# Output stores split by tile half with a new store count, plus reordering of the score matmuls and the Gelu table probe in the steady loop

A Trainium2 kernel in raw Bass, reviewed for correctness before it was run.

## The reference

~~~python
import numpy as np
import jax
import jax.numpy as jnp
def _softmax(x, axis=-1):
    return jax.nn.softmax(x, axis=axis)
def _gelu(x):
    return jax.nn.gelu(x, approximate=True)
def _silu(x):
    return jax.nn.silu(x)
def _sigmoid(x):
    return jax.nn.sigmoid(x)
def _layernorm(x, axis=-1, eps=1e-5):
    m = jnp.mean(x, axis=axis, keepdims=True)
    v = jnp.var(x, axis=axis, keepdims=True)
    return (x - m) / jnp.sqrt(v + eps)
def _scatter_add(tgt, idx, src, axis=0):
    return tgt.at[idx].add(src)
def _segment_sum(src, seg, n):
    return jax.ops.segment_sum(src, seg, n)
kernel_name = 'mk_conv_seq_d1_conv_nhwc128_78db3b'
def setup_inputs(seed: int = 0):
    np.random.seed(seed)
    _w = jnp.asarray
    def _rec_inputs():
        import jax
        import jax.numpy as jnp
        _gk = jax.random.key(seed)
        x = -0.0003957 + 1 * jax.random.normal(jax.random.fold_in(_gk, 1), (32, 56, 56, 128), jnp.float32)
        return x
    x = _rec_inputs()
    def _L0_conv_setup():
        import jax, jax.numpy as jnp
        import numpy as np
        B, H, W, C = (32, 56, 56, 128)
        WS, SS, NH = (7, 3, 4)
        HD = C // NH
        N = WS * WS
        NW = H // WS * (W // WS)
        def _rel_index():
            coords = np.stack(np.meshgrid(np.arange(WS), np.arange(WS), indexing='ij'))
            coords = coords.reshape(2, -1)
            rel = coords[:, :, None] - coords[:, None, :]
            rel = rel.transpose(1, 2, 0) + WS - 1
            rel[:, :, 0] *= 2 * WS - 1
            return rel.sum(-1)
        REL_IDX = jnp.asarray(_rel_index())
        def _attn_mask():
            img = np.zeros((H, W))
            cnt = 0
            for h in (slice(0, -WS), slice(-WS, -SS), slice(-SS, None)):
                for w in (slice(0, -WS), slice(-WS, -SS), slice(-SS, None)):
                    img[h, w] = cnt
                    cnt += 1
            mw = img.reshape(H // WS, WS, W // WS, WS).transpose(0, 2, 1, 3).reshape(-1, N)
            diff = mw[:, None, :] - mw[:, :, None]
            return jnp.asarray(np.where(diff != 0, -100.0, 0.0).astype(np.float32))
        MASK = _attn_mask()
        def _ln(x, g, b):
            mu = x.mean(-1, keepdims=True)
            var = x.var(-1, keepdims=True)
            return (x - mu) * jax.lax.rsqrt(var + 1e-05) * g + b
        def _win_part(x):
            x = x.reshape(B, H // WS, WS, W // WS, WS, C)
            return x.transpose(0, 1, 3, 2, 4, 5).reshape(-1, N, C)
        def _win_rev(w):
            x = w.reshape(B, H // WS, W // WS, WS, WS, C)
            return x.transpose(0, 1, 3, 2, 4, 5).reshape(B, H, W, C)
        key = jax.random.key(seed)
        ks = jax.random.split(key, 8)
        s = 0.02
        f = lambda k, shp: jax.random.normal(k, shp, jnp.float32) * s
        return {'x': jax.random.normal(ks[0], (B, H, W, C), jnp.float32), 'g1': jnp.ones((C,), jnp.float32), 'b1': jnp.zeros((C,), jnp.float32), 'w_qkv': f(ks[1], (C, 3 * C)), 'b_qkv': jnp.zeros((3 * C,), jnp.float32), 'w_proj': f(ks[2], (C, C)), 'b_proj': jnp.zeros((C,), jnp.float32), 'rel_table': f(ks[3], ((2 * WS - 1) ** 2, NH)), 'g2': jnp.ones((C,), jnp.float32), 'b2': jnp.zeros((C,), jnp.float32), 'w_fc1': f(ks[4], (C, 4 * C)), 'b_fc1': jnp.zeros((4 * C,), jnp.float32), 'w_fc2': f(ks[5], (4 * C, C)), 'b_fc2': jnp.zeros((C,), jnp.float32)}
    _L0_conv_all = _L0_conv_setup()
    _L0_conv_in = {k: v for k, v in _L0_conv_all.items() if k in ('g1', 'b1', 'w_qkv', 'b_qkv', 'w_proj', 'b_proj', 'rel_table', 'g2', 'b2', 'w_fc1', 'b_fc1', 'w_fc2', 'b_fc2', )}
    del _L0_conv_all
    return {
        "x": x,
        "L0_conv_g1": _L0_conv_in["g1"],
        "L0_conv_b1": _L0_conv_in["b1"],
        "L0_conv_w_qkv": _L0_conv_in["w_qkv"],
        "L0_conv_b_qkv": _L0_conv_in["b_qkv"],
        "L0_conv_w_proj": _L0_conv_in["w_proj"],
        "L0_conv_b_proj": _L0_conv_in["b_proj"],
        "L0_conv_rel_table": _L0_conv_in["rel_table"],
        "L0_conv_g2": _L0_conv_in["g2"],
        "L0_conv_b2": _L0_conv_in["b2"],
        "L0_conv_w_fc1": _L0_conv_in["w_fc1"],
        "L0_conv_b_fc1": _L0_conv_in["b_fc1"],
        "L0_conv_w_fc2": _L0_conv_in["w_fc2"],
        "L0_conv_b_fc2": _L0_conv_in["b_fc2"],
    }
def reference(x, L0_conv_g1, L0_conv_b1, L0_conv_w_qkv, L0_conv_b_qkv, L0_conv_w_proj, L0_conv_b_proj, L0_conv_rel_table, L0_conv_g2, L0_conv_b2, L0_conv_w_fc1, L0_conv_b_fc1, L0_conv_w_fc2, L0_conv_b_fc2):
    import jax
    import jax.numpy as jnp
    def _L0_conv_ref(x, g1, b1, w_qkv, b_qkv, w_proj, b_proj, rel_table, g2, b2, w_fc1, b_fc1, w_fc2, b_fc2):
        import jax, jax.numpy as jnp
        import numpy as np
        B, H, W, C = (32, 56, 56, 128)
        WS, SS, NH = (7, 3, 4)
        HD = C // NH
        N = WS * WS
        NW = H // WS * (W // WS)
        def _rel_index():
            coords = np.stack(np.meshgrid(np.arange(WS), np.arange(WS), indexing='ij'))
            coords = coords.reshape(2, -1)
            rel = coords[:, :, None] - coords[:, None, :]
            rel = rel.transpose(1, 2, 0) + WS - 1
            rel[:, :, 0] *= 2 * WS - 1
            return rel.sum(-1)
        REL_IDX = jnp.asarray(_rel_index())
        def _attn_mask():
            img = np.zeros((H, W))
            cnt = 0
            for h in (slice(0, -WS), slice(-WS, -SS), slice(-SS, None)):
                for w in (slice(0, -WS), slice(-WS, -SS), slice(-SS, None)):
                    img[h, w] = cnt
                    cnt += 1
            mw = img.reshape(H // WS, WS, W // WS, WS).transpose(0, 2, 1, 3).reshape(-1, N)
            diff = mw[:, None, :] - mw[:, :, None]
            return jnp.asarray(np.where(diff != 0, -100.0, 0.0).astype(np.float32))
        MASK = _attn_mask()
        def _ln(x, g, b):
            mu = x.mean(-1, keepdims=True)
            var = x.var(-1, keepdims=True)
            return (x - mu) * jax.lax.rsqrt(var + 1e-05) * g + b
        def _win_part(x):
            x = x.reshape(B, H // WS, WS, W // WS, WS, C)
            return x.transpose(0, 1, 3, 2, 4, 5).reshape(-1, N, C)
        def _win_rev(w):
            x = w.reshape(B, H // WS, W // WS, WS, WS, C)
            return x.transpose(0, 1, 3, 2, 4, 5).reshape(B, H, W, C)
        shortcut = x
        h = _ln(x, g1, b1)
        h = jnp.roll(h, (-SS, -SS), axis=(1, 2))
        xw = _win_part(h)
        qkv = xw @ w_qkv + b_qkv
        q, k, v = [t.reshape(-1, N, NH, HD).transpose(0, 2, 1, 3) for t in jnp.split(qkv, 3, axis=-1)]
        attn = jnp.einsum('whnd,whmd->whnm', q * HD ** (-0.5), k)
        bias = rel_table[REL_IDX].transpose(2, 0, 1)
        attn = attn + bias[None]
        attn = attn.reshape(B, NW, NH, N, N) + MASK[None, :, None]
        attn = jax.nn.softmax(attn.reshape(-1, NH, N, N), axis=-1)
        out = jnp.einsum('whnm,whmd->whnd', attn, v)
        out = out.transpose(0, 2, 1, 3).reshape(-1, N, C) @ w_proj + b_proj
        h = _win_rev(out)
        h = jnp.roll(h, (SS, SS), axis=(1, 2))
        x = shortcut + h
        h2 = _ln(x, g2, b2)
        h2 = jax.nn.gelu(h2 @ w_fc1 + b_fc1, approximate=False) @ w_fc2 + b_fc2
        return x + h2
    def _gn(v, G=32, eps=1e-5):
        B_, H_, W_, C_ = v.shape
        g = v.reshape(B_, H_, W_, G, C_ // G)
        m = jnp.mean(g, axis=(1, 2, 4), keepdims=True)
        s = jnp.var(g, axis=(1, 2, 4), keepdims=True)
        return ((g - m) / jnp.sqrt(s + eps)).reshape(v.shape)
    def _ln_c(v, eps=1e-6):
        m = jnp.mean(v, axis=-1, keepdims=True)
        s = jnp.var(v, axis=-1, keepdims=True)
        return (v - m) / jnp.sqrt(s + eps)
    def _ln_t(v, eps=1e-5):
        m = jnp.mean(v, axis=-1, keepdims=True)
        s = jnp.var(v, axis=-1, keepdims=True)
        return (v - m) / jnp.sqrt(s + eps)
    def _to_tokens(v):
        B_, H_, W_, C_ = v.shape
        return v.reshape(B_, H_ * W_, C_)
    def _from_tokens(t, like):
        return t.reshape(like.shape)
    x = _L0_conv_ref(x, L0_conv_g1, L0_conv_b1, L0_conv_w_qkv, L0_conv_b_qkv, L0_conv_w_proj, L0_conv_b_proj, L0_conv_rel_table, L0_conv_g2, L0_conv_b2, L0_conv_w_fc1, L0_conv_b_fc1, L0_conv_w_fc2, L0_conv_b_fc2)
    return x
_drawn_inputs = setup_inputs
def setup_inputs(seed=0):
    import zlib
    import numpy as np
    out = dict(_drawn_inputs(seed))
    spreads = {'L0_conv_g1': (1.0, 0.6),
     'L0_conv_b1': (0.0, 0.8),
     'L0_conv_b_qkv': (0.0, 0.411),
     'L0_conv_b_proj': (0.0, 0.1),
     'L0_conv_g2': (1.0, 0.6),
     'L0_conv_b2': (0.0, 0.8),
     'L0_conv_b_fc1': (0.0, 0.323),
     'L0_conv_b_fc2': (0.0, 0.1)}
    factors = {'L0_conv_w_qkv': 5.636, 'L0_conv_rel_table': 27.231}
    for name, (base, spread) in spreads.items():
        noise = np.random.default_rng([zlib.crc32(name.encode()), seed]).standard_normal(out[name].shape)
        drawn = base * np.exp(spread * noise) if base else spread * noise
        out[name] = jnp.asarray(drawn.astype(out[name].dtype))
    for name, factor in factors.items():
        out[name] = (out[name] * factor).astype(out[name].dtype)
    return out
~~~

## The kernel before

This version passed the check below.

Parts that the change does not touch are left out, as marked.

~~~python
from contextlib import ExitStack
import numpy as np
import concourse.bass as bass
from concourse import mybir
F32 = mybir.dt.float32
F32R = mybir.dt.float32r
ALU = mybir.AluOpType
ACT = mybir.ActivationFunctionType
AX_X = mybir.AxisListType.X
ROWS = COLS = 56
C = 128
HEADS = 4
HD = C // HEADS
WIN = 7
SHIFT = 3
N = WIN * WIN
HIDDEN = 4 * C
CHUNKS = HIDDEN // C
WINDOWS = COLS // WIN
PAIRS = WINDOWS // 2
HALF = 64
BANDS = 2
BAND = WINDOWS * N
STEP_ROWS = BANDS * WIN
STEPS = ROWS // STEP_ROWS
TOK = BANDS * COLS
TILES = WIN
STEP = TILES * TOK
IMG = ROWS * COLS
FIRST = 4
HALVES = ((0, FIRST), (FIRST, TILES))
ROLLED = ((SHIFT, 0, 48), (SHIFT + 48, 48, COLS - SHIFT - 48), (0, COLS - SHIFT, SHIFT))
LOADS = [2 * len(ROLLED), 2 * len(ROLLED), 2 * len(ROLLED), 3 * len(ROLLED)]
SCALE = float(HD) ** -0.5
EPS = 1e-5
def wait(eng, sem, value):
    if value > 0:
        eng.wait_ge(sem, value)
def swin_block(nc, x, g1, b1, w_qkv, b_qkv, w_proj, b_proj, rel_slices, g2, b2, w_fc1, b_fc1, w_fc2,
               b_fc2, mask, out):
    images = x.shape[0]
    steps = images * STEPS
    def upto(k):
        return min(k, steps - 1) + 1
    with ExitStack() as ctx:
        def sb(name, shape, dt=F32):
            return ctx.enter_context(nc.sbuf_tensor(name, shape, dt))
        def sem(name):
            return ctx.enter_context(nc.semaphore(name))
        x_in = sb("x_in", [TOK, STEPS, TILES, C])
        stream = sb("stream", [TOK, STEPS, TILES, C])
        xn1 = sb("xn1", [TOK, TILES, C])
        xn2 = sb("xn2", [TOK, TILES, C])
        raw1 = sb("raw1", [TOK, TILES, 6])
        raw2 = sb("raw2", [TOK, TILES, 6])
        part1 = sb("part1", [TOK, 4, TILES])
        part2 = sb("part2", [TOK, 4, TILES])
# ... lines 58 to 109 left out
        psum = ctx.enter_context(nc.psum_tensor("psum", [128, 8, 512], F32))
        S_BANK, QKVO_BANK, TOK_BANK = 0, 4, 6
        QKV_PREP_BANK, PREP_BANK = 2, 3
# ... lines 113 to 138 left out
        x_loaded = [sem(f"x_loaded{i}") for i in range(STEPS)]
        out_stored = [sem(f"out_stored{i}") for i in range(STEPS)]
        def sems(name, n=2):
            return [sem(f"{name}{i}") for i in range(n)]
        raw1_done = sem("raw1_done")
        parts1_done = sem("parts1_done")
# ... lines 145 to 183 left out
        exp_done = sems("exp_done")
        probsT_copied = sems("probsT_copied")
        x2T_copied = sems("x2T_copied")
        gelu_loaded = sem("gelu_loaded")
        gelu_done = sems("gelu_done", BANDS * CHUNKS)
        V_BANK, Q_BANK, K_BANK = (1, 1), (1, 0), (0, 0)
        def qkvo_psum(bank):
            return psum[:, QKVO_BANK + bank, :]
        def o_psum(band, parity):
            return psum[:, QKVO_BANK + parity, band * PAIRS * N:(band + 1) * PAIRS * N]
        def scores_psum(band):
            return psum[:, S_BANK + 2 * band:S_BANK + 2 * band + 2, 0:BAND]
        def tok_psum(h):
            return psum[:, TOK_BANK + h % 2, :]
        def v_copy(band):
            rows = HALF + N
            return (vs[0:rows, band, :, :].rearrange("m a c -> m (a c)"),
                    qkvo_psum(V_BANK[band])[0:rows, :])
        def token_pieces(s, dram, img, tile, lo=0, hi=WIN, bands=(0, 1)):
            pieces = []
            for band in bands:
                row = STEP_ROWS * s + WIN * band + SHIFT
                whole = min(WIN, ROWS - row)
                for first, t0, t1 in ((row, 0, whole), (0, whole, WIN)):
                    first += max(lo - t0, 0)
                    t0, t1 = max(t0, lo), min(t1, hi)
                    if t0 < t1:
                        rows = dram[img, first * COLS:(first + t1 - t0) * COLS, :].rearrange("(t p) c -> p t c", p=COLS)
                        for col, p, n in ROLLED:
                            p += COLS * band
                            pieces.append((rows[col:col + n, :, :], tile[p:p + n, t0:t1, :]))
            assert (lo, hi) != (0, WIN) or len(pieces) == LOADS[s]
            return pieces
        def dma_count(s, img):
            return img * (16 * LOADS[s]) + 16 * LOADS[s]
        def store_last(eng, h, bands):
            eng.wait_ge(out_added[h], steps)
            for dst, src in token_pieces(STEPS - 1, out, images - 1, stream[:, STEPS - 1, :, :], *HALVES[h], bands):
                eng.dma_start(dst, src).then_inc(out_stored[STEPS - 1], 16)
        def load_rel(eng, half):
            eng.wait_ge(rel_cleared, 1)
            for ni in range(WIN):
                p, i0 = HALF * half + WIN * ni, WIN - 1 - ni
                eng.dma_start(rel[p:p + WIN, :, :],
                              rel_slices[:, half, :, i0:i0 + WIN, :].rearrange("q h i j -> q h (i j)")).then_inc(rel_loaded, 16)
        block = ctx.enter_context(nc.Block())
        @block.sync
        def _(sp):
            def load(img, s):
                for src, dst in token_pieces(s, x, img, x_in[:, s, :, :]):
                    sp.dma_start(dst, src).then_inc(x_loaded[s], 16)
            def store(img, s):
                for dst, src in token_pieces(s, out, img, stream[:, s, :, :]):
                    sp.dma_start(dst, src).then_inc(out_stored[s], 16)
            load(0, 0)
            load(0, 1)
            for dst, src in ((wproj[:, :], w_proj), (brow_proj_in[:, :], b_proj.to_broadcast([TOK, C]))):
                sp.dma_start(dst, src).then_inc(proj_loaded, 16)
            sp.dma_start(mask_sb[:, :, :, :], mask).then_inc(mask_loaded, 16)
            load_rel(sp, 0)
            for s in range(2, STEPS):
                load(0, s)
            for n in range(steps + 1):
                if n + STEPS < steps:
                    wait(sp, x_biased, upto(n))
                    wait(sp, xn1_ready[0], upto(n))
                    wait(sp, xn1_ready[1], upto(n))
                    load((n + STEPS) // STEPS, n % STEPS)
                if n >= 2:
                    wait(sp, out_added[0], upto(n - 2))
                    wait(sp, out_added[1], upto(n - 2))
                    store((n - 2) // STEPS, (n - 2) % STEPS)
            store_last(sp, 1, (0,))
            store_last(sp, 0, (0,))
            for s in range(STEPS - 1):
                sp.wait_ge(out_stored[s], dma_count(s, images - 1))
            sp.wait_ge(out_stored[STEPS - 1], dma_count(STEPS - 1, images - 2) + 16 * 4 * len(ROLLED))
        @block.gpsimd
        def _(pool):
            pool.memset(ident[:, :], 0.0).then_inc(ident_zeroed, 1)
            pool.wait_ge(ident_zeroed, 1)
            pool.affine_select(out=ident[:, :], in_=ident[:, :], compare_op=ALU.not_equal, fill=1.0, base=0,
                               pattern=[[-1, 128]], channel_multiplier=1).then_inc(ident_ready, 1)
            pool.memset(minus_half[:, :], -0.5).then_inc(minus_half_ready, 1)
            pool.wait_ge(minus_half_ready, 1)
            pool.memset(xT[:, :, :, :, N:HALF].rearrange("c s b w n -> c (s b w) n"), 0.0).then_inc(xT_cleared, 1)
            def normalise_probs(band):
                p = probs[:, band, :, :, 0:N].rearrange("p f w m -> p (f w) m")
                r = row_inv[:, band, :, :].rearrange("p f w -> p (f w)")
                pool.tensor_tensor(p, p, r.unsqueeze(2).to_broadcast([128, 2 * WINDOWS, N]),
                                   ALU.mult).then_inc(probs_normed[band], 1)
            def power(rstd, ve, ready):
                pool.tensor_tensor(rstd[:, :], ve[:, :], minus_half[:, :], ALU.pow).then_inc(ready, 1)
            def add_row(k, src, row, ready):
                pool.tensor_tensor(stream[:, k % STEPS, :, :], src[:, k % STEPS, :, :],
                                   row[:, :].unsqueeze(1).to_broadcast([TOK, TILES, C]), ALU.add).then_inc(ready, 1)
            pool.wait_ge(var1_ready, 1)
            power(rstd1, ve1, rstd1_ready)
            pool.wait_ge(var1_ready, 2)
            power(rstd1, ve1, rstd1_ready)
            pool.wait_ge(var1_ready, 3)
# ... lines 285 to 308 left out
            power(rstd1, ve1, rstd1_ready)
            pool.wait_ge(var2_ready, 2)
            power(rstd2, ve2, rstd2_ready)
            pool.wait_ge(inv_ready[0], 3)
            normalise_probs(0)
            pool.wait_ge(inv_ready[1], 3)
            normalise_probs(1)
            pool.wait_ge(xn2_ready[0], 2)
            add_row(1, stream, brow_fc2, x1_biased)
            pool.wait_ge(var1_ready, 6)
            power(rstd1, ve1, rstd1_ready)
            pool.wait_ge(var2_ready, 3)
            power(rstd2, ve2, rstd2_ready)
            pool.wait_ge(inv_ready[0], 4)
            normalise_probs(0)
            pool.wait_ge(inv_ready[1], 4)
            normalise_probs(1)
            pool.wait_ge(x_loaded[(3) % STEPS], dma_count((3) % STEPS, (3) // STEPS))
            add_row(3, x_in, brow_proj, x_biased)
            pool.wait_ge(var1_ready, 7)
            power(rstd1, ve1, rstd1_ready)
            for n in range(4, steps - 4):
                add_row(n - 2, stream, brow_fc2, x1_biased)
                pool.wait_ge(x_loaded[n % STEPS], dma_count(n % STEPS, n // STEPS))
                pool.wait_ge(out_stored[n % STEPS], dma_count(n % STEPS, n // STEPS - 1))
                add_row(n, x_in, brow_proj, x_biased)
                pool.wait_ge(var2_ready, n)
                power(rstd2, ve2, rstd2_ready)
                pool.wait_ge(inv_ready[0], n + 1)
                normalise_probs(0)
                pool.wait_ge(inv_ready[1], n + 1)
                normalise_probs(1)
                pool.wait_ge(var1_ready, n + 4)
                power(rstd1, ve1, rstd1_ready)
            add_row(steps - 6, stream, brow_fc2, x1_biased)
            pool.wait_ge(x_loaded[(steps - 4) % STEPS], dma_count((steps - 4) % STEPS, (steps - 4) // STEPS))
            pool.wait_ge(out_stored[(steps - 4) % STEPS], dma_count((steps - 4) % STEPS, (steps - 4) // STEPS - 1))
            add_row(steps - 4, x_in, brow_proj, x_biased)
            pool.wait_ge(var2_ready, steps - 4)
            power(rstd2, ve2, rstd2_ready)
            pool.wait_ge(inv_ready[0], steps - 3)
            normalise_probs(0)
            pool.wait_ge(inv_ready[1], steps - 3)
            normalise_probs(1)
            pool.wait_ge(x_loaded[(steps - 3) % STEPS], dma_count((steps - 3) % STEPS, (steps - 3) // STEPS))
            pool.wait_ge(out_stored[(steps - 3) % STEPS], dma_count((steps - 3) % STEPS, (steps - 3) // STEPS - 1))
            add_row(steps - 3, x_in, brow_proj, x_biased)
            pool.wait_ge(var1_ready, steps)
            power(rstd1, ve1, rstd1_ready)
            add_row(steps - 5, stream, brow_fc2, x1_biased)
            pool.wait_ge(var2_ready, steps - 3)
            power(rstd2, ve2, rstd2_ready)
            pool.wait_ge(xn2_ready[0], steps - 3)
            add_row(steps - 4, stream, brow_fc2, x1_biased)
            pool.wait_ge(inv_ready[0], steps - 2)
            normalise_probs(0)
            pool.wait_ge(inv_ready[1], steps - 2)
            normalise_probs(1)
            pool.wait_ge(x_loaded[(steps - 2) % STEPS], dma_count((steps - 2) % STEPS, (steps - 2) // STEPS))
            pool.wait_ge(out_stored[(steps - 2) % STEPS], dma_count((steps - 2) % STEPS, (steps - 2) // STEPS - 1))
            add_row(steps - 2, x_in, brow_proj, x_biased)
            pool.wait_ge(x_loaded[(steps - 1) % STEPS], dma_count((steps - 1) % STEPS, (steps - 1) // STEPS))
            pool.wait_ge(out_stored[(steps - 1) % STEPS], dma_count((steps - 1) % STEPS, (steps - 1) // STEPS - 1))
            pool.wait_ge(out_added[1], steps - 4)
            add_row(steps - 1, x_in, brow_proj, x_biased)
            pool.wait_ge(var2_ready, steps - 2)
            power(rstd2, ve2, rstd2_ready)
            pool.wait_ge(inv_ready[1], steps - 1)
            normalise_probs(1)
            pool.wait_ge(inv_ready[0], steps - 1)
            normalise_probs(0)
            pool.wait_ge(xn2_ready[1], steps - 2)
            add_row(steps - 3, stream, brow_fc2, x1_biased)
            pool.wait_ge(var2_ready, steps - 1)
            power(rstd2, ve2, rstd2_ready)
            pool.wait_ge(xn2_ready[1], steps - 1)
            add_row(steps - 2, stream, brow_fc2, x1_biased)
            pool.wait_ge(inv_ready[0], steps)
            normalise_probs(0)
            pool.wait_ge(inv_ready[1], steps)
            normalise_probs(1)
            pool.wait_ge(var2_ready, steps)
            power(rstd2, ve2, rstd2_ready)
            pool.wait_ge(xn2_ready[1], steps)
            add_row(steps - 1, stream, brow_fc2, x1_biased)
        @block.scalar
        def _(act):
            for dst, src in ((vecs[:, 0:1], g1), (vecs[:, 1:2], b1), (wqkv[:, :], w_qkv), (bqkv[:, :], b_qkv)):
                act.dma_start(dst, src).then_inc(front_loaded, 16)
            load_rel(act, 1)
            for dst, src in ((wfc1_raw[:, :], w_fc1), (vecs[:, 2:3], g2), (vecs[:, 3:4], b2), (bfc1[:, :], b_fc1),
                             (wfc2[:, :, :], w_fc2.rearrange("(k p) n -> p k n", p=C)),
                             (brow_fc2[:, :], b_fc2.to_broadcast([TOK, C]))):
                act.dma_start(dst, src).then_inc(back_loaded, 16)
            act.wait_ge(cleared, 1)
            def exp(band):
# ... lines 405 to 407 left out
            def copy_probsT(k, band):
                rows = HALF + N
                for f in range(2):
                    wait(act, probsT_made[band], 2 * upto(k - 1) + f + 1)
                    act.activation(probsT[:, band, f, :, :, :].rearrange("p a q n -> p a (q n)")[:, :, 0:rows],
                                   psum[:, S_BANK + 2 * band + f, :].rearrange("p (a n) -> p a n", a=PAIRS)[:, :, 0:rows],
                                   ACT.Copy).then_inc(probsT_copied[band], 1)
            def copy_o(band):
                image = oT[:, :, band, :].rearrange("c i (a w j) -> c w a i j", w=2, j=WIN)
# ... lines 417 to 420 left out
            def copy_x(k, h):
                t0, t1 = HALVES[h]
                for band in range(BANDS):
                    rows = tok_psum(h)[:, 0:(t1 - t0) * TOK].rearrange("c (t b j) -> c t b j", b=BANDS, j=COLS)
# ... lines 425 to 431 left out
            def copy_x2(h):
                t0, t1 = HALVES[h]
                act.activation(x2T_hi[:, t0 * TOK:t1 * TOK], tok_psum(h)[:, 0:(t1 - t0) * TOK],
                               ACT.Copy).then_inc(x2T_copied[h], 1)
# ... lines 436 to 445 left out
            def gelu(c):
                band, chunk = divmod(c, CHUNKS)
                act.activation(hT[:, chunk, band * BAND:(band + 1) * BAND], tok_psum(c)[:, 0:BAND],
                               ACT.Gelu, bias=bias_h[:, chunk:chunk + 1]).then_inc(gelu_done[c], 1)
            def load_gelu_table():
                act.activation(table_probe[:, :], parity_one[:, 0:1], ACT.Gelu).then_inc(gelu_loaded, 1)
            act.wait_ge(xT_made[1], 1)
            copy_x(0, 1)
# ... lines 454 to 543 left out
            round_x(3, 0)
            load_gelu_table()
            act.wait_ge(q_made[0], 4)
            copy_q(0)
# ... lines 548 to 589 left out
            round_x(4, 1)
            act.wait_ge(gelu_loaded, 1)
            load_gelu_table()
            act.wait_ge(gelu_loaded, 2)
            load_gelu_table()
            act.wait_ge(x2T_made[0], 3)
            copy_x2(0)
# ... lines 597 to 622 left out
            copy_k(1)
            act.wait_ge(gelu_loaded, 3)
            load_gelu_table()
            act.wait_ge(fc1_made[4], 3)
            gelu(4)
# ... lines 628 to 659 left out
            act.wait_ge(fc1_made[5], 4)
            gelu(5)
            act.wait_ge(fc1_made[6], 4)
            gelu(6)
            act.wait_ge(q_made[1], 6)
            copy_q(1)
            for n in range(4, steps - 4):
                act.wait_ge(xT_made[1], n + 3)
                copy_x(n + 2, 1)
                act.wait_ge(k_made[1], n + 2)
                copy_k(1)
                act.wait_ge(fc1_made[4], n)
                gelu(4)
                act.wait_ge(fc1_made[7], n)
                gelu(7)
                copy_v()
                act.wait_ge(xT_made[0], n + 3)
                copy_x(n + 2, 0)
                act.wait_ge(xT_copied[0], n + 3)
                round_x(n + 2, 0)
                exp(0)
                round_x(n + 2, 1)
                act.wait_ge(scores_shifted[1], n + 2)
                exp(1)
                act.wait_ge(gelu_loaded, n)
                load_gelu_table()
                act.wait_ge(q_made[0], n + 3)
                copy_q(0)
                act.wait_ge(x2T_made[0], n + 1)
                copy_x2(0)
                copy_k(0)
                act.wait_ge(x2T_made[1], n + 1)
                copy_x2(1)
                copy_probsT(n + 1, 0)
                act.wait_ge(fc1_made[0], n + 1)
                gelu(0)
                act.wait_ge(fc1_made[1], n + 1)
                gelu(1)
                copy_probsT(n + 1, 1)
                act.wait_ge(fc1_made[3], n + 1)
                gelu(3)
                gelu(2)
                act.wait_ge(o_made[1], n + 2)
                copy_o(1)
                copy_o(0)
                act.wait_ge(fc1_made[5], n + 1)
                gelu(5)
                act.wait_ge(fc1_made[6], n + 1)
                gelu(6)
                act.wait_ge(q_made[1], n + 3)
                copy_q(1)
            act.wait_ge(xT_made[1], steps - 1)
            copy_x(steps - 2, 1)
            act.wait_ge(k_made[1], steps - 2)
            copy_k(1)
            act.wait_ge(fc1_made[4], steps - 4)
            gelu(4)
            act.wait_ge(gelu_loaded, steps - 4)
            load_gelu_table()
            act.wait_ge(gelu_loaded, steps - 3)
            load_gelu_table()
            act.wait_ge(fc1_made[7], steps - 4)
            gelu(7)
            copy_v()
            act.wait_ge(xT_made[0], steps - 1)
            copy_x(steps - 2, 0)
            act.wait_ge(scores_shifted[0], steps - 2)
            exp(0)
            act.wait_ge(scores_shifted[1], steps - 2)
            exp(1)
            act.wait_ge(xT_copied[0], steps - 1)
            round_x(steps - 2, 0)
            act.wait_ge(gelu_loaded, steps - 2)
            load_gelu_table()
            round_x(steps - 2, 1)
            act.wait_ge(x2T_made[0], steps - 3)
# ... lines 736 to 777 left out
            copy_q(0)
            act.wait_ge(gelu_loaded, steps - 1)
            load_gelu_table()
            act.wait_ge(x2T_made[0], steps - 2)
            copy_x2(0)
# ... lines 783 to 866 left out
        def _(dve):
# ... lines 868 to 908 left out
            def make_bias_rel(last_band, ready):
# ... lines 910 to 915 left out
                last.then_inc(ready, 1)
            def raw_stats(src, raw, t0, t1):
                for t in range(t0, t1):
                    last = dve.bn_stats(raw[:, t, :], src[:, t, :])
                return last
            def mean_var(raw, part, mean, ve, raw_done, parts_done, stats_done, ready, n):
                mean0, mean1 = raw[:, :, 1], raw[:, :, 4]
                wait(dve, raw_done, n)
                dve.tensor_tensor(part[:, 0, :], mean0, mean1, ALU.add)
                dve.tensor_tensor(part[:, 1, :], mean0, mean1, ALU.subtract)
                dve.scalar_tensor_tensor(part[:, 2, :], raw[:, :, 2], C * EPS, raw[:, :, 5], ALU.add,
                                         ALU.add).then_inc(parts_done, 1)
                wait(dve, parts_done, n)
                dve.tensor_scalar(mean[:, :], part[:, 0, :], 0.5, None, ALU.mult)
                dve.scalar_tensor_tensor(part[:, 3, :], part[:, 1, :], 0.25, part[:, 1, :], ALU.mult,
                                         ALU.mult).then_inc(stats_done, 1)
                wait(dve, stats_done, n)
                dve.scalar_tensor_tensor(ve[:, :], part[:, 2, :], 1.0 / C, part[:, 3, :], ALU.mult,
                                         ALU.add).then_inc(ready, 1)
            def normalise(dst, src, mean, rstd, ready, h):
                for t in range(*HALVES[h]):
                    last = dve.tensor_scalar(dst[:, t, :], src[:, t, :], mean[:, t:t + 1], rstd[:, t:t + 1],
                                             ALU.subtract, ALU.mult)
                last.then_inc(ready[h], 1)
# ... lines 940 to 943 left out
            def shift_scores(k, band):
# ... lines 945 to 948 left out
                dve.tensor_tensor(made, made, bias_rel[:, last_band, :, :, :].rearrange("p f w m -> p f (w m)"),
                                  ALU.add).then_inc(scores_biased[band], 1)
                wait(dve, scores_biased[band], upto(k))
                dve.tensor_reduce(mx, biased, AX_X, ALU.max).then_inc(max_done[band], 1)
                wait(dve, max_done[band], upto(k))
                dve.tensor_tensor(scores[:, band, :, :, :], biased, mx.unsqueeze(3).to_broadcast([128, 2, WINDOWS, N]),
                                  ALU.subtract).then_inc(scores_shifted[band], 1)
            def inverse_sums(k, band):
# ... lines 957 to 959 left out
                dve.tensor_reduce(s, p, AX_X, ALU.add).then_inc(sum_done[band], 1)
                wait(dve, sum_done[band], upto(k))
                dve.reciprocal(r, s).then_inc(inv_ready[band], 1)
            def add_to_stream(k, h, ready, bank=None):
                made = tok_psum(h) if bank is None else psum[:, bank, :]
                t0, t1 = HALVES[h]
                s = stream[:, k % STEPS, t0:t1, :].rearrange("p t c -> p (t c)")
                dve.tensor_tensor(s, made[0:TOK, 0:(t1 - t0) * C], s, ALU.add).then_inc(ready[h], 1)
# ... lines 968 to 972 left out
            def split_x2(h):
                t0, t1 = HALVES[h]
                dve.tensor_tensor(x2T_lo[:, t0 * TOK:t1 * TOK], tok_psum(h)[:, 0:(t1 - t0) * TOK],
                                  x2T_hi[:, t0 * TOK:t1 * TOK], ALU.subtract).then_inc(x2T_split[h], 1)
            dve.wait_ge(x_loaded[(0) % STEPS], dma_count((0) % STEPS, (0) // STEPS))
            stats1(0)
            dve.wait_ge(raw1_done, 1)
            mean_var(raw1, part1, mean1, ve1, raw1_done, parts1_done, stats1_done, var1_ready, upto(0))
            dve.wait_ge(bias_products, 1)
            make_biases()
# ... lines 983 to 994 left out
            dve.wait_ge(raw1_done, 2)
            mean_var(raw1, part1, mean1, ve1, raw1_done, parts1_done, stats1_done, var1_ready, upto(1))
            dve.wait_ge(x_loaded[(2) % STEPS], dma_count((2) % STEPS, (2) // STEPS))
            stats1(2)
# ... lines 999 to 1325 left out
        def _(pe):
            def make_scores(band):
                for w in range(WINDOWS):
                    cols = slice(w * N, (w + 1) * N)
# ... lines 1330 to 1335 left out
                last.then_inc(scores_made[band], 1)
            def transpose_tiles(src, h, made):
                t0, t1 = HALVES[h]
                for t in range(t0, t1):
# ... lines 1340 to 1360 left out
            def product(made, w_hi, w_lo, x_hi, x_lo):
                pe.matmul(made, w_hi, x_hi, start=True, stop=False)
                pe.matmul(made, w_lo, x_hi, start=False, stop=False)
                return pe.matmul(made, w_hi, x_lo, start=False, stop=True)
            def qk_product(k, bank, part, band):
                made = qkvo_psum(bank)[:, 0:BAND]
                return product(made, wqk_hi[:, part, :], wqk_lo[:, part, :], xT_hi[:, band, :],
                               xT_lo[:, band, :])
            def make_q(k, band):
# ... lines 1370 to 1379 left out
            def project(h):
                t0, t1 = HALVES[h]
                for t in range(t0, t1):
                    last = pe.matmul(tok_psum(h)[0:TOK, (t - t0) * C:(t - t0 + 1) * C],
# ... lines 1384 to 1390 left out
            def make_out(h, bank=None):
                made = tok_psum(h) if bank is None else psum[:, bank, :]
                t0, t1 = HALVES[h]
                for t in range(t0, t1):
                    for chunk in range(CHUNKS):
# ... lines 1396 to 1439 left out
            pe.wait_ge(q_copied[0], 1)
            make_scores(0)
            pe.wait_ge(q_copied[1], 1)
            make_k(0, 1)
            make_values(0, 0)
            pe.wait_ge(k_copied[1], 1)
            pe.wait_ge(bias_h_ready, 1)
            make_scores(1)
            transpose_tiles(xn1, 1, xT_made)
            pe.wait_ge(v_copied[0], 1)
# ... lines 1450 to 1456 left out
            transpose_probs(0)
            pe.wait_ge(probsT_copied[0], 2)
            make_scores(0)
            pe.wait_ge(xn1_ready[1], 3)
            transpose_tiles(xn1, 1, xT_made)
# ... lines 1462 to 1465 left out
            transpose_tiles(xn1, 0, xT_made)
            pe.wait_ge(probsT_copied[1], 2)
            attend(1)
            pe.wait_ge(o_copied[0], 1)
# ... lines 1470 to 1477 left out
            pe.wait_ge(k_copied[1], 2)
            make_scores(1)
            pe.wait_ge(xT_split[0], 3)
            make_k(2, 0)
# ... lines 1482 to 1487 left out
            pe.wait_ge(k_copied[0], 3)
            make_scores(0)
            pe.wait_ge(x2T_split[0], 1)
            make_hidden(3)
# ... lines 1492 to 1497 left out
            attend(0)
            pe.wait_ge(probsT_copied[1], 4)
            attend(1)
            pe.wait_ge(x2T_split[1], 1)
# ... lines 1502 to 1525 left out
            pe.wait_ge(k_copied[1], 3)
            make_scores(1)
            pe.wait_ge(gelu_done[4], 1)
            transpose_tiles(xn1, 0, xT_made)
# ... lines 1530 to 1544 left out
            attend(0)
            make_scores(0)
            pe.wait_ge(x2T_split[0], 2)
            make_hidden(0)
            pe.wait_ge(probsT_copied[1], 6)
            attend(1)
            make_hidden(1)
# ... lines 1552 to 1573 left out
            pe.wait_ge(k_copied[1], 4)
            make_scores(1)
            pe.wait_ge(gelu_done[4], 2)
            transpose_tiles(xn1, 0, xT_made)
# ... lines 1578 to 1596 left out
            make_hidden(1)
            pe.wait_ge(probsT_copied[0], 8)
            attend(0)
            pe.wait_ge(probsT_copied[1], 8)
            attend(1)
            pe.wait_ge(gelu_done[0], 3)
# ... lines 1603 to 1610 left out
            make_hidden(3)
            make_scores(0)
            pe.wait_ge(gelu_done[3], 3)
            make_hidden(5)
# ... lines 1615 to 1622 left out
            for n in range(4, steps - 4):
                pe.wait_ge(xT_copied[1], n + 2)
                make_hidden(7)
                pe.wait_ge(k_copied[1], n + 1)
                make_scores(1)
                pe.wait_ge(gelu_done[4], n - 1)
                transpose_tiles(xn1, 0, xT_made)
                pe.wait_ge(gelu_done[7], n - 1)
                make_out(1)
                pe.wait_ge(xT_copied[0], n + 2)
                make_out(0)
                pe.wait_ge(v_copied[0], n + 1)
                pe.wait_ge(xT_split[0], n + 2)
                make_q(n + 1, 0)
                make_k(n + 1, 0)
                pe.wait_ge(out_added[0], n - 1)
                transpose_tiles(xn2, 0, x2T_made)
                pe.wait_ge(probs_normed[0], n + 1)
                transpose_probs(0)
                pe.wait_ge(xn2_ready[1], n)
                transpose_tiles(xn2, 1, x2T_made)
                pe.wait_ge(q_copied[0], n + 2)
                make_values(n, 1)
                pe.wait_ge(x2T_split[0], n)
                make_hidden(0)
                pe.wait_ge(x2T_split[1], n)
                make_hidden(1)
                pe.wait_ge(probs_normed[1], n + 1)
                transpose_probs(1)
                pe.wait_ge(gelu_done[0], n)
                make_hidden(2)
                pe.wait_ge(gelu_done[1], n)
                make_hidden(3)
                pe.wait_ge(probsT_copied[0], 2 * (n + 1))
                make_scores(0)
                pe.wait_ge(v_copied[1], n + 1)
                attend(0)
                pe.wait_ge(probsT_copied[1], 2 * (n + 1))
                attend(1)
                pe.wait_ge(gelu_done[3], n)
                make_hidden(5)
                pe.wait_ge(gelu_done[2], n)
                make_hidden(6)
                pe.wait_ge(o_copied[0], n + 1)
                pe.wait_ge(o_copied[1], n + 1)
                pe.wait_ge(xT_split[1], n + 2)
                make_q(n + 1, 1)
                pe.wait_ge(gelu_done[5], n)
                project(1)
                pe.wait_ge(gelu_done[6], n)
                project(0)
                make_values(n + 1, 0)
                pe.wait_ge(residual_added[1], n + 1)
                transpose_tiles(xn1, 1, xT_made)
                pe.wait_ge(q_copied[1], n + 2)
                make_k(n + 1, 1)
                pe.wait_ge(residual_added[0], n + 1)
                make_hidden(4)
            pe.wait_ge(xT_copied[1], steps - 2)
            make_hidden(7)
            pe.wait_ge(k_copied[1], steps - 3)
            make_scores(1)
            pe.wait_ge(gelu_done[4], steps - 5)
            transpose_tiles(xn1, 0, xT_made)
# ... lines 1687 to 1706 left out
            transpose_probs(1)
            pe.wait_ge(probsT_copied[0], 2 * (steps - 3))
            pe.wait_ge(v_copied[1], steps - 3)
            attend(0)
# ... lines 1711 to 1713 left out
            make_hidden(3)
            pe.wait_ge(probsT_copied[1], 2 * (steps - 3))
            attend(1)
            pe.wait_ge(gelu_done[3], steps - 4)
# ... lines 1718 to 1725 left out
            make_hidden(6)
            make_scores(0)
            pe.wait_ge(residual_added[1], steps - 3)
            transpose_tiles(xn1, 1, xT_made)
# ... lines 1730 to 1735 left out
            pe.wait_ge(k_copied[1], steps - 2)
            make_scores(1)
            pe.wait_ge(gelu_done[4], steps - 4)
            transpose_tiles(xn1, 0, xT_made)
# ... lines 1740 to 1760 left out
            make_hidden(2)
            pe.wait_ge(probsT_copied[0], 2 * (steps - 2))
            make_scores(0)
            attend(0)
            pe.wait_ge(probsT_copied[1], 2 * (steps - 2))
            attend(1)
            pe.wait_ge(gelu_done[1], steps - 3)
# ... lines 1768 to 1790 left out
            pe.wait_ge(k_copied[1], steps - 1)
            make_scores(1)
            pe.wait_ge(gelu_done[7], steps - 3)
            make_out(0)
# ... lines 1795 to 1812 left out
            attend(1)
            pe.wait_ge(probsT_copied[0], 2 * (steps - 1))
            attend(0)
            make_scores(0)
            pe.wait_ge(o_copied[1], steps - 1)
            pe.wait_ge(x2T_split[1], steps - 2)
# ... lines 1819 to 1838 left out
            pe.wait_ge(k_copied[1], steps)
            make_scores(1)
            pe.wait_ge(gelu_done[7], steps - 2)
            make_out(0)
# ... lines 1843 to 1853 left out
            make_hidden(1)
            pe.wait_ge(probsT_copied[0], 2 * steps)
            attend(0)
            pe.wait_ge(probs_normed[1], steps)
# ... lines 1858 to 1861 left out
            make_hidden(3)
            pe.wait_ge(probsT_copied[1], 2 * steps)
            attend(1)
            pe.wait_ge(gelu_done[2], steps - 1)
# ... lines 1866 to 1904 left out
def window_mask():
# ... lines 1906 to 1908 left out
    for last_band in range(2):
        for w in range(WINDOWS):
            region = (2 * part[last_band][:, None] + part[int(w == WINDOWS - 1)][None, :]).reshape(-1)
            differ = region[:, None] != region[None, :]
            for p0 in (0, HALF):
                full[p0:p0 + N, last_band, w, :] = np.where(differ, -100.0, 0.0)
    return full
def kernel(x, L0_conv_g1, L0_conv_b1, L0_conv_w_qkv, L0_conv_b_qkv, L0_conv_w_proj, L0_conv_b_proj,
           L0_conv_rel_table, L0_conv_g2, L0_conv_b2, L0_conv_w_fc1, L0_conv_b_fc1, L0_conv_w_fc2,
# ... lines 1918 to 1944 left out
    for name, a in laid.items():
        arrays[f"in_{name}"] = np.ascontiguousarray(a)
        aps.append(nc.dram_tensor(f"in_{name}", a.shape, F32, kind="ExternalInput").ap())
    aps.append(nc.dram_tensor("out", (shape[0], IMG, C), F32, kind="ExternalOutput").ap())
# ... lines 1949 to 1952 left out
~~~

## The change

Each step's output is stored in two halves, so half 1, whose final add comes first in the steady loop, can leave while half 0 is still being computed. Because the number of store DMAs per step changes, `STORES` and `store_count` give the semaphore totals for stores, separate from `dma_count` for loads. In the steady loop the tensor engine makes the next band-0 scores as soon as the band-0 probabilities have been copied out. The Gelu table probe moves later in the scalar engine's trip.

~~~diff
--- before.py
+++ after.py
@@ -29,8 +29,9 @@
 IMG = ROWS * COLS
 FIRST = 4
 HALVES = ((0, FIRST), (FIRST, TILES))
 ROLLED = ((SHIFT, 0, 48), (SHIFT + 48, 48, COLS - SHIFT - 48), (0, COLS - SHIFT, SHIFT))
+STORES = 4 * len(ROLLED)
 LOADS = [2 * len(ROLLED), 2 * len(ROLLED), 2 * len(ROLLED), 3 * len(ROLLED)]
 SCALE = float(HD) ** -0.5
 EPS = 1e-5
 def wait(eng, sem, value):
@@ -215,8 +216,10 @@
             assert (lo, hi) != (0, WIN) or len(pieces) == LOADS[s]
             return pieces
         def dma_count(s, img):
             return img * (16 * LOADS[s]) + 16 * LOADS[s]
+        def store_count(img):
+            return (img + 1) * 16 * STORES
         def store_last(eng, h, bands):
             eng.wait_ge(out_added[h], steps)
             for dst, src in token_pieces(STEPS - 1, out, images - 1, stream[:, STEPS - 1, :, :], *HALVES[h], bands):
                 eng.dma_start(dst, src).then_inc(out_stored[STEPS - 1], 16)
@@ -231,10 +234,10 @@
         def _(sp):
             def load(img, s):
                 for src, dst in token_pieces(s, x, img, x_in[:, s, :, :]):
                     sp.dma_start(dst, src).then_inc(x_loaded[s], 16)
-            def store(img, s):
-                for dst, src in token_pieces(s, out, img, stream[:, s, :, :]):
+            def store(img, s, h):
+                for dst, src in token_pieces(s, out, img, stream[:, s, :, :], *HALVES[h]):
                     sp.dma_start(dst, src).then_inc(out_stored[s], 16)
             load(0, 0)
             load(0, 1)
             for dst, src in ((wproj[:, :], w_proj), (brow_proj_in[:, :], b_proj.to_broadcast([TOK, C]))):
@@ -249,16 +252,17 @@
                     wait(sp, xn1_ready[0], upto(n))
                     wait(sp, xn1_ready[1], upto(n))
                     load((n + STEPS) // STEPS, n % STEPS)
                 if n >= 2:
+                    wait(sp, out_added[1], upto(n - 2))
+                    store((n - 2) // STEPS, (n - 2) % STEPS, 1)
                     wait(sp, out_added[0], upto(n - 2))
-                    wait(sp, out_added[1], upto(n - 2))
-                    store((n - 2) // STEPS, (n - 2) % STEPS)
+                    store((n - 2) // STEPS, (n - 2) % STEPS, 0)
             store_last(sp, 1, (0,))
             store_last(sp, 0, (0,))
             for s in range(STEPS - 1):
                 sp.wait_ge(out_stored[s], dma_count(s, images - 1))
-            sp.wait_ge(out_stored[STEPS - 1], dma_count(STEPS - 1, images - 2) + 16 * 4 * len(ROLLED))
+            sp.wait_ge(out_stored[STEPS - 1], store_count(images - 1))
         @block.gpsimd
         def _(pool):
             pool.memset(ident[:, :], 0.0).then_inc(ident_zeroed, 1)
             pool.wait_ge(ident_zeroed, 1)
@@ -329,9 +333,9 @@
             power(rstd1, ve1, rstd1_ready)
             for n in range(4, steps - 4):
                 add_row(n - 2, stream, brow_fc2, x1_biased)
                 pool.wait_ge(x_loaded[n % STEPS], dma_count(n % STEPS, n // STEPS))
-                pool.wait_ge(out_stored[n % STEPS], dma_count(n % STEPS, n // STEPS - 1))
+                pool.wait_ge(out_stored[n % STEPS], store_count(n // STEPS - 1))
                 add_row(n, x_in, brow_proj, x_biased)
                 pool.wait_ge(var2_ready, n)
                 power(rstd2, ve2, rstd2_ready)
                 pool.wait_ge(inv_ready[0], n + 1)
@@ -341,18 +345,18 @@
                 pool.wait_ge(var1_ready, n + 4)
                 power(rstd1, ve1, rstd1_ready)
             add_row(steps - 6, stream, brow_fc2, x1_biased)
             pool.wait_ge(x_loaded[(steps - 4) % STEPS], dma_count((steps - 4) % STEPS, (steps - 4) // STEPS))
-            pool.wait_ge(out_stored[(steps - 4) % STEPS], dma_count((steps - 4) % STEPS, (steps - 4) // STEPS - 1))
+            pool.wait_ge(out_stored[(steps - 4) % STEPS], store_count((steps - 4) // STEPS - 1))
             add_row(steps - 4, x_in, brow_proj, x_biased)
             pool.wait_ge(var2_ready, steps - 4)
             power(rstd2, ve2, rstd2_ready)
             pool.wait_ge(inv_ready[0], steps - 3)
             normalise_probs(0)
             pool.wait_ge(inv_ready[1], steps - 3)
             normalise_probs(1)
             pool.wait_ge(x_loaded[(steps - 3) % STEPS], dma_count((steps - 3) % STEPS, (steps - 3) // STEPS))
-            pool.wait_ge(out_stored[(steps - 3) % STEPS], dma_count((steps - 3) % STEPS, (steps - 3) // STEPS - 1))
+            pool.wait_ge(out_stored[(steps - 3) % STEPS], store_count((steps - 3) // STEPS - 1))
             add_row(steps - 3, x_in, brow_proj, x_biased)
             pool.wait_ge(var1_ready, steps)
             power(rstd1, ve1, rstd1_ready)
             add_row(steps - 5, stream, brow_fc2, x1_biased)
@@ -367,9 +371,9 @@
             pool.wait_ge(x_loaded[(steps - 2) % STEPS], dma_count((steps - 2) % STEPS, (steps - 2) // STEPS))
             pool.wait_ge(out_stored[(steps - 2) % STEPS], dma_count((steps - 2) % STEPS, (steps - 2) // STEPS - 1))
             add_row(steps - 2, x_in, brow_proj, x_biased)
             pool.wait_ge(x_loaded[(steps - 1) % STEPS], dma_count((steps - 1) % STEPS, (steps - 1) // STEPS))
-            pool.wait_ge(out_stored[(steps - 1) % STEPS], dma_count((steps - 1) % STEPS, (steps - 1) // STEPS - 1))
+            pool.wait_ge(out_stored[(steps - 1) % STEPS], store_count((steps - 1) // STEPS - 1))
             pool.wait_ge(out_added[1], steps - 4)
             add_row(steps - 1, x_in, brow_proj, x_biased)
             pool.wait_ge(var2_ready, steps - 2)
             power(rstd2, ve2, rstd2_ready)
@@ -680,10 +684,8 @@
                 exp(0)
                 round_x(n + 2, 1)
                 act.wait_ge(scores_shifted[1], n + 2)
                 exp(1)
-                act.wait_ge(gelu_loaded, n)
-                load_gelu_table()
                 act.wait_ge(q_made[0], n + 3)
                 copy_q(0)
                 act.wait_ge(x2T_made[0], n + 1)
                 copy_x2(0)
@@ -703,8 +705,10 @@
                 copy_o(1)
                 copy_o(0)
                 act.wait_ge(fc1_made[5], n + 1)
                 gelu(5)
+                act.wait_ge(gelu_loaded, n)
+                load_gelu_table()
                 act.wait_ge(fc1_made[6], n + 1)
                 gelu(6)
                 act.wait_ge(q_made[1], n + 3)
                 copy_q(1)
@@ -1646,16 +1650,16 @@
                 pe.wait_ge(x2T_split[0], n)
                 make_hidden(0)
                 pe.wait_ge(x2T_split[1], n)
                 make_hidden(1)
+                pe.wait_ge(probsT_copied[0], 2 * (n + 1))
+                make_scores(0)
                 pe.wait_ge(probs_normed[1], n + 1)
                 transpose_probs(1)
                 pe.wait_ge(gelu_done[0], n)
                 make_hidden(2)
                 pe.wait_ge(gelu_done[1], n)
                 make_hidden(3)
-                pe.wait_ge(probsT_copied[0], 2 * (n + 1))
-                make_scores(0)
                 pe.wait_ge(v_copied[1], n + 1)
                 attend(0)
                 pe.wait_ge(probsT_copied[1], 2 * (n + 1))
                 attend(1)
~~~

## The check

The check is the build for the chip, then a run in the instruction-level simulator with its race detector on. The run must end, and the outputs must be finite and agree with the reference within bounds. The ways it can end:

A. it passes
B. a data race: two accesses to the same memory (SBUF, PSUM or DRAM) that nothing orders, a PSUM bank conflict among them
C. a semaphore race: a wait that different increments can meet, or an increment or clear that is not ordered with a wait and can change what the wait sees
D. deadlock or hang: instructions wait on each other for ever, whether the build finds the cycle, the simulator stops, or the run times out
E. NaN or inf turns up in an output or on the way
F. wrong values: finite, but they differ from the reference by more than the check allows
G. a read of memory that was never written or still holds another tile's data, or an access out of bounds
H. the build refuses the kernel: no space, an operand or instruction that the hardware rules do not allow, or a check of the builder such as low-precision accumulation
I. the chip stops the program with an error

## The review, before the run

With 32 images, `steps` is 128 and slot `s` serves steps s, s+4, and so on.

**Store counts.** `token_pieces` with `HALVES[h]` gives 3 pieces per band and half.
- For s = 0..2, `whole` is 7, so both halves come from one run.
- For s = 3, band 1 starts at row 52 and `whole` is 4. Half (0,4) takes only the first run and half (4,7) only the wrapped run.
- Every step therefore issues 12 DMAs, 192 increments, and `STORES = 12` is right for all slots. `dma_count` still uses `LOADS` = 6, 6, 6, 9.
- The last slot-3 store is made by four half-and-band pieces of 3 DMAs each, so `store_count(images - 1)` = 6144 is right.

**Waits on `out_stored`.** Pool must not overwrite `stream[:, s]` with the next image until the old store has read it.
- The loop and the tail waits for steps-4, steps-3 and steps-1 use `store_count`.
- The wait for steps-2 still reads `dma_count((steps - 2) % STEPS, (steps - 2) // STEPS - 1)`. That is slot 2, image 30: 31 × 96 = 2976.
- The store of step 122 finishes at 31 × 192 = 5952. Pool already passed 5760 on this semaphore at n = 122, so the 2976 wait holds nothing back.

**Does anything else order `add_row(126, x_in, ...)` after the store of step 122?**
- `x_loaded[2]` does not. Sync issues `load` of step 126 in trip 122, while the store of step 122 is issued in trip 124.
- Pool's waits on slots 0 and 1 cover the stores of steps 120 and 121 only.
- The wait on slot 3, which covers step 123, comes after the write.
- `inv_ready` and `xn2_ready` speak for engine work, not for a store DMA's reads.
- The visible code has no other wait on `out_stored` before this write.

Pool's write of `stream[:, 2, :, :]` and twelve DMA reads of it are unordered. The DMAs may well have finished in simulated time, so values may be right, but a happens-before detector has no edge to use.

**End of kernel.** `sp.wait_ge(out_stored[s], dma_count(s, images - 1))` waits for 3072 of 6144 on slots 0 to 2. The last stores are not awaited there. This is a second stale count, but it comes after the Pool write.

**Semaphore ambiguity.** 2976 = 15 × 192 + 96 falls in the middle of image 15's twelve concurrent DMAs. A detector that ignores Pool's earlier 5760 wait could call that a semaphore race. Pool's previous wait makes it settled already.

**Split stores.** Half 1 waits for `out_added[1]` and half 0 for `out_added[0]`. `add_to_stream` writes disjoint tile ranges, so storing half 1 during the half-0 add is safe.

**Score reorder.**
- `make_scores(0)` writes banks 0 and 1, where the transposed band-0 probabilities sat. Its wait `probsT_copied[0] >= 2 * (n + 1)` moved with it.
- Q is covered by `q_copied[0]`. K is covered because ACT runs `copy_k(0)` before `copy_probsT`.
- Before that copy, ACT waits for nothing made by `transpose_probs(1)` or `make_hidden(2)` and `(3)`, so there is no cycle.
- `transpose_probs(1)` uses banks 2 and 3, and `attend(0)` still follows the same wait.

**Gelu probe.** One increment per trip remains, and `wait_ge(gelu_loaded, n)` still matches. It only writes `table_probe`, so numerics do not change.

**Shapes and build.** No operand shape, dtype or allocation changes apart from DMA slices. No new uninitialised read appears.

The least trusted place is Pool's tail wait before `add_row(steps - 2, x_in, brow_proj, x_biased)`.

Chances: A 9%, B 72%, C 13%, D 2%, E 0.5%, F 2%, G 0.5%, H 0.5%, I 0.5%.

Forecast: B

## The result

The version failed with a data race.

~~~text
RaceCondition: Single-core race (core 0)
WRITE(stream) without proper synchronization with prior op READ(stream) that updates out_stored2 to 5776, but this WRITE only waited on out_stored2 >= 5760. The prior op is SDMA packets on HWDGE queue of SP (qSPDynamicHW) engines 0,1,2,3,4,5,6,7,8,9,10,11,12,13,14,15 (#2338 on engine 0).
Prior Instruction I-3008 :  SP DMACopy wait:S[out_added1]>=123 out=[dt.float32@out_set+12293504:[[128, 48], [7168, 3], [1, 128]]] in=[dt.float32@stream_set+2304:[[3584, 48], [128, 3], [1, 128]]] queue=qSPDynamicHW mode=Copy oob_is_err=True cce_op=AluOpType.bypass single_packet=False ant_dge_precooked=True  update:S[out_stored2]+=16
Current Instruction I-4615 :  PL TensorTensor wait:S[out_stored2]>=2976 out=[dt.float32@stream_set+1792:[[3584, 112], [1, 896]]] in=[dt.float32@x_in_set+1792:[[3584, 112], [1, 896]], dt.float32@brow_proj_set:[[128, 112], [0, 7], [1, 128]]] op=AluOpType.add  update:S[x_biased]++1
~~~

## The repair

A later version passed the same check. Against the failing version:

~~~diff
--- before.py
+++ after.py
@@ -254,19 +254,19 @@
                     load((n + STEPS) // STEPS, n % STEPS)
                 if n >= 2:
                     wait(sp, out_added[1], upto(n - 2))
                     store((n - 2) // STEPS, (n - 2) % STEPS, 1)
                     wait(sp, out_added[0], upto(n - 2))
                     store((n - 2) // STEPS, (n - 2) % STEPS, 0)
             store_last(sp, 1, (0,))
             store_last(sp, 0, (0,))
             for s in range(STEPS - 1):
-                sp.wait_ge(out_stored[s], dma_count(s, images - 1))
+                sp.wait_ge(out_stored[s], store_count(images - 1))
             sp.wait_ge(out_stored[STEPS - 1], store_count(images - 1))
         @block.gpsimd
         def _(pool):
             pool.memset(ident[:, :], 0.0).then_inc(ident_zeroed, 1)
             pool.wait_ge(ident_zeroed, 1)
             pool.affine_select(out=ident[:, :], in_=ident[:, :], compare_op=ALU.not_equal, fill=1.0, base=0,
                                pattern=[[-1, 128]], channel_multiplier=1).then_inc(ident_ready, 1)
             pool.memset(minus_half[:, :], -0.5).then_inc(minus_half_ready, 1)
             pool.wait_ge(minus_half_ready, 1)
@@ -363,19 +363,19 @@
             pool.wait_ge(var2_ready, steps - 3)
             power(rstd2, ve2, rstd2_ready)
             pool.wait_ge(xn2_ready[0], steps - 3)
             add_row(steps - 4, stream, brow_fc2, x1_biased)
             pool.wait_ge(inv_ready[0], steps - 2)
             normalise_probs(0)
             pool.wait_ge(inv_ready[1], steps - 2)
             normalise_probs(1)
             pool.wait_ge(x_loaded[(steps - 2) % STEPS], dma_count((steps - 2) % STEPS, (steps - 2) // STEPS))
-            pool.wait_ge(out_stored[(steps - 2) % STEPS], dma_count((steps - 2) % STEPS, (steps - 2) // STEPS - 1))
+            pool.wait_ge(out_stored[(steps - 2) % STEPS], store_count((steps - 2) // STEPS - 1))
             add_row(steps - 2, x_in, brow_proj, x_biased)
             pool.wait_ge(x_loaded[(steps - 1) % STEPS], dma_count((steps - 1) % STEPS, (steps - 1) // STEPS))
             pool.wait_ge(out_stored[(steps - 1) % STEPS], store_count((steps - 1) // STEPS - 1))
             pool.wait_ge(out_added[1], steps - 4)
             add_row(steps - 1, x_in, brow_proj, x_biased)
             pool.wait_ge(var2_ready, steps - 2)
             power(rstd2, ve2, rstd2_ready)
             pool.wait_ge(inv_ready[1], steps - 1)
             normalise_probs(1)
~~~

## Which parts matter

Each of these was run through the same check:

- only the part of the repair at lines 263 to 263 (from `sp.wait_ge(out_stored[s], dma_count(s, images - 1))`) of the failing version: failed with a data race, as before
- only the part of the repair at lines 372 to 372 (from `pool.wait_ge(out_stored[(steps - 2) % STEPS], dma_count((steps - 2) % `) of the failing version: failed with a semaphore race ("SemaphoreRace: The program ends on core 0 but no engine of the core is ordered after these semaphore increments. Wait for each on core 0 before the program ends (a plain Pool drain also waits for Pool's own DMAs): /   semaphore $130 out_stored0: SP (I-3037) (incremented it to 5984), SP (I-3038) (incremented it to 6000), SP (I-3039) (incremented it to 6016), 7 more, and last SP (I-3048) (incremented it to 6144) /   semaphore $131 out_stored1: SP (I-3051) (incremented it to 5984), SP (I-3052) (incremented it to 6000), SP (I-3053) (incremented it to 6016), ")

## Why

**The fault.** The change doubles the store DMAs per step in slots 0 to 2. Each half from `token_pieces(..., *HALVES[h])` yields 3 pieces per band, so a step issues 2 × 2 × 3 = 12 DMAs and adds 192 to `out_stored[s]`. Before, slots 0 to 2 issued 6 DMAs and added 96.

Seven waits on `out_stored` are visible. Five were moved to `store_count`. Two still count by `dma_count`, which uses the load total of 6:

- In Pool, before `add_row(steps - 2, x_in, brow_proj, x_biased)`: `dma_count((steps - 2) % STEPS, (steps - 2) // STEPS - 1)`.
- At the end of sync: `sp.wait_ge(out_stored[s], dma_count(s, images - 1))` for slots 0 to 2.

**How the message comes about.** With 32 images, `steps` is 128 and `steps - 2` is step 126, in slot 2. Its predecessor in the slot is step 122, of image 30.

1. At n = 122 the Pool loop waits for `store_count(29)` = 30 × 192 = 5760. This is the 5760 in the message.
2. In trip n = 124 sync waits for `out_added[1]` at 123 and stores half 1 of step 122. Its first DMA takes `out_stored2` to 5776. The source offset fits: 2304 = 2 × 896 for slot 2, plus 4 × 128 for tile 4.
3. Pool reaches `add_row(126, ...)` with the wait 31 × 96 = 2976. Pool is already known to be past 5760, so this wait adds nothing.
4. Pool then writes `stream_set+1792`, all 896 elements of slot 2, which contain the tiles that the DMA reads.

No other visible wait of Pool orders this write after step 122's store. Under the old counting 2976 was the full total for 31 stores. It became too small when the stores were split.

**The repair.** The line in Pool becomes `store_count(30)` = 5952, the value after all twelve DMAs of step 122. This is a cure: the write now follows the completion of every read.

Run alone, that line removes the data race, and the check then stops on a semaphore race at the end of the program. The listed increments on slot 0 run from 5984 to 6144; those on slot 1 start at 5984 too, and the message is cut off after 6016. The old final wait asked for 32 × 96 = 3072, while the last store ends at 6144. `store_count(images - 1)` makes sync wait for all of them.

Run alone, the final-wait line leaves the data race as it was, so it has no part in the reported failure. Both lines are needed to pass.

The half-1-first order, the other converted waits, the moved `make_scores(0)` and the moved `load_gelu_table()` stay in the version that passes.

**Not settled.** The second message begins at 5984, although the first increment of the last store would be 5968; nothing shown explains why that one is missing. The message is cut off before any entry for slot 2. Whether the simulated outputs of the failing version were right is not shown.

## On a chip

Yes, it could do harm: if the store of step 122 were still reading slot 2 when Pool wrote step 126's data there, the bytes read after that write would be stored wrong. The Trainium skill, "DMA: Bandwidth & Descriptors", names the completion semaphore as the ordering a kernel author has for DMAs, and here Pool does not wait for it. Whether the timing on a chip would let the two overlap is not shown.

## The review in hindsight

The review was right on the letter and on the line. The deciding step was to list each wait on `out_stored` against the new total of 192 per step and to find that the wait for `steps - 2` "still reads `dma_count((steps - 2) % STEPS, (steps - 2) // STEPS - 1)`", with 2976 against a needed 5952.

It then asked whether anything else ordered the write, and closed `x_loaded[2]` and the waits on slots 0, 1 and 3 one by one. Its statement that Pool had "already passed 5760 on this semaphore at n = 122" fits the tool's message, which gives 5760 as the highest value this write was known to have waited for.

It also found the second stale count, 3072 of 6144 at the end of sync, and placed it after the Pool write. The partial runs confirm both the fault and that order.

## What to carry to other kernels

When a transfer is split into more DMAs, every wait on its semaphore has to be recounted, including the unrolled tail trips and the final waits that keep the program from ending early. A wait that is now too low does not hang: it can pass before the transfer is complete, and then nothing in it orders the next write to the buffer after that transfer. Compare each threshold with the total after the exact transfer it must cover, and with what that engine has already waited for. Fixing one stale wait can expose the next, as the run with only the Pool line repaired shows.
